# A change to a kernel

A Trainium2 kernel in Tile. Each change is traced through the code before it is run; then its result is given, and at the end why.

## The inputs

The reference program's inputs, by name, type and shape:

~~~text
x: float32 [8, 112, 256]
ctx_512: float32 [8, 375, 128]
L0_attn_Wih_q: float32 [1024, 256]
L0_attn_Whh_q: float32 [1024, 256]
L0_attn_b_q: float32 [1024]
L0_attn_Wih_k: float32 [1024, 256]
L0_attn_Whh_k: float32 [1024, 256]
L0_attn_b_k: float32 [1024]
L0_attn_Wq1: float32 [64, 256]
L0_attn_bq1: float32 [64]
L0_attn_Wq2: float32 [1024, 64]
L0_attn_bq2: float32 [1024]
L0_attn_Wk1: float32 [64, 256]
L0_attn_bk1: float32 [64]
L0_attn_Wk2: float32 [256, 64]
L0_attn_bk2: float32 [256]
L0_attn_Wv: float32 [256, 256]
L0_attn_bv: float32 [256]
L0_attn_Wo: float32 [256, 1024]
L0_xattn_Wq: float32 [256, 256]
L0_xattn_bq: float32 [256]
L0_xattn_Wk: float32 [128, 256]
L0_xattn_bk: float32 [256]
L0_xattn_Wv: float32 [128, 256]
L0_xattn_bv: float32 [256]
L0_ffn_w_gate: int32 [768, 256]
L0_ffn_w_up: int32 [768, 256]
L0_ffn_w_down: int32 [256, 768]
L1_attn_Wq: float32 [256, 256]
L1_attn_bq: float32 [256]
L1_attn_Wk: float32 [256, 256]
L1_attn_bk: float32 [256]
L1_attn_Wv: float32 [256, 256]
L1_attn_bv: float32 [256]
L1_attn_Wo: float32 [256, 256]
L1_attn_bo: float32 [256]
L1_xattn_Wq: float32 [256, 256]
L1_xattn_bq: float32 [256]
L1_xattn_Wk: float32 [128, 256]
L1_xattn_bk: float32 [256]
L1_xattn_Wv: float32 [128, 256]
L1_xattn_bv: float32 [256]
L1_xattn_Wo: float32 [256, 256]
L1_xattn_bo: float32 [256]
L1_ffn_gate_w: float32 [9, 256]
L1_ffn_dyn_gate_w: float32 [8, 128, 256]
L1_ffn_dyn_up_w: float32 [8, 128, 256]
L1_ffn_dyn_down_w: float32 [8, 256, 128]
L1_ffn_sh_gate_w: float32 [1, 512, 256]
L1_ffn_sh_up_w: float32 [1, 512, 256]
L1_ffn_sh_down_w: float32 [1, 256, 512]
L2_attn_Wq: float32 [256, 1024]
L2_attn_Wk: float32 [256, 512]
L2_attn_Wv: float32 [256, 512]
L2_attn_Wo: float32 [1024, 256]
L2_xattn_ln1_g: float32 [256]
L2_xattn_ln1_b: float32 [256]
L2_xattn_ln2_g: float32 [256]
L2_xattn_ln2_b: float32 [256]
L2_xattn_a1_wq: float32 [16, 256, 32]
L2_xattn_a1_wk: float32 [16, 256, 32]
L2_xattn_a1_wv: float32 [16, 256, 32]
L2_xattn_a1_li1_w: float32 [512, 256]
L2_xattn_a1_li1_b: float32 [256]
L2_xattn_a1_lnx_g: float32 [256]
L2_xattn_a1_lnx_b: float32 [256]
L2_xattn_a1_lny_g: float32 [256]
L2_xattn_a1_lny_b: float32 [256]
L2_xattn_a1_ln3_g: float32 [256]
L2_xattn_a1_ln3_b: float32 [256]
L2_xattn_a1_li2_w: float32 [256, 1024]
L2_xattn_a1_li2_b: float32 [1024]
L2_xattn_a1_li3_w: float32 [1024, 256]
L2_xattn_a1_li3_b: float32 [256]
L2_xattn_a2_wq: float32 [16, 256, 32]
L2_xattn_a2_wk: float32 [16, 128, 32]
L2_xattn_a2_wv: float32 [16, 128, 32]
L2_xattn_a2_li1_w: float32 [512, 256]
L2_xattn_a2_li1_b: float32 [256]
L2_xattn_a2_lnx_g: float32 [256]
L2_xattn_a2_lnx_b: float32 [256]
L2_xattn_a2_lny_g: float32 [128]
L2_xattn_a2_lny_b: float32 [128]
L2_xattn_a2_ln3_g: float32 [256]
L2_xattn_a2_ln3_b: float32 [256]
L2_xattn_a2_li2_w: float32 [256, 1024]
L2_xattn_a2_li2_b: float32 [1024]
L2_xattn_a2_li3_w: float32 [1024, 256]
L2_xattn_a2_li3_b: float32 [256]
L2_ffn_w1_w: float32 [1024, 256]
L2_ffn_w1_s: float32 [1024]
L2_ffn_w2_w: float32 [1024, 256]
L2_ffn_w2_s: float32 [1024]
L2_ffn_h1_w: float32 [1024, 1024]
L2_ffn_h1_s: float32 [1024]
L2_ffn_h2_w: float32 [1024, 1024]
L2_ffn_h2_s: float32 [1024]
L2_ffn_w3_w: float32 [256, 1024]
L2_ffn_w3_s: float32 [256]
L3_attn_Wp: float32 [256, 40]
L3_attn_bp: float32 [40]
L3_attn_Wv: float32 [256, 256]
L3_attn_Wo: float32 [256, 256]
L3_xattn_Wq: float32 [256, 256]
L3_xattn_Wkv: float32 [512, 128]
L3_xattn_Wo: float32 [256, 256]
L3_ffn_gate_w: float32 [1024, 256]
L3_ffn_up_w: float32 [1024, 256]
L3_ffn_down_w: float32 [256, 1024]
L3_ffn_s_in: float32 [1]
L3_ffn_s_in_down: float32 [1]
~~~

## The kernel

This version passes the check below. Parts that the changes do not touch are left out, as marked.

~~~python
# ... lines 1 to 4 stand in the diff
from concourse import bass_isa, mybir
from concourse._compat import with_exitstack
F32 = mybir.dt.float32
I32 = mybir.dt.int32
BF16 = mybir.dt.bfloat16
I16 = mybir.dt.int16
AF = mybir.ActivationFunctionType
ALU = mybir.AluOpType
AX = mybir.AxisListType
ET = mybir.EngineType
PSUM = bass.MemoryType.PSUM
P = 128
S, NB, D = 112, 8, 256
T = S * NB
HT = T // 2
HB = NB // 2
CTX, CH, NCH, DC = 375, 125, 3, 128
COLS = 2048
NBUF = 8
NEG = -1.0e30
EPS = 1e-5
TINY = 1.1754944e-38
def _fm(w):
# ... lines 28 to 59 left out
def _weights(inp):
    def g(layer):
        return lambda name: inp[f"{layer}_{name}"]
# ... lines 63 to 163 left out
    for n in ("h1", "h2"):
        for j in range(4):
            blobs.append([(f"l2f_{n}_{j}", _fm(f(f"{n}_w")[256 * j : 256 * j + 256].T))])
    blobs.append([("l2f_w3", _fm(f("w3_w").T))])
    v2 = [(f"l2f_{n}_s", _col(f(f"{n}_s"))) for n in ("w1", "w2", "h1", "h2")]
    for pf in ("a1", "a2"):
        for n in ("lnx_g", "lnx_b", "lny_g", "lny_b", "ln3_g", "ln3_b", "li2_b"):
            v2.append((f"{pf}_{n}", _col(xa(f"{pf}_{n}"))))
# ... lines 172 to 194 left out
    return blobs, ints, raw, v0 + v1 + v2 + v3
# ... lines 196 to 222 left out
def _lay(parts, cols=None):
    at, where = 0, {}
    width = cols or sum(a.shape[1] for _, a in parts)
    out = np.zeros((P, width), np.float32)
    for name, a in parts:
        assert a.dtype == np.float32, name
        out[: a.shape[0], at : at + a.shape[1]] = a
        where[name] = (at, *a.shape)
        at += a.shape[1]
    assert at <= width
    return out, where, at
def _pack(inp):
    blobs, ints, raw, vec = _weights(inp)
    laid = [_lay(b, COLS) for b in blobs]
    where = {n: (i, *w) for i, (_, ws, _) in enumerate(laid) for n, w in ws.items()}
    v, vw, _ = _lay(vec)
    c, cw, _ = _lay(_constants())
    arrays = {
        "in_x": np.ascontiguousarray(inp["x"]),
        "in_ctx": np.ascontiguousarray(inp["ctx_512"].reshape(NB * NCH, CH, DC).swapaxes(0, 1)),
        "in_ctxT": np.ascontiguousarray(inp["ctx_512"].reshape(NB * CTX, DC).T),
        "in_w": np.stack([a for a, _, _ in laid]),
        "in_wint": np.stack(ints),
        "in_wq": np.stack(raw),
        "in_vec": v,
# ... lines 248 to 253 stand in the diff
        self.tiles, self.dead = [], 0
        self.load()
    def load(self):
        while len(self.tiles) < min(len(self.used), self.dead + NBUF):
            i = len(self.tiles)
            t = self.pool.tile([P, COLS], F32, tag="w", name=f"w{i}")
            n = self.used[i]
            self.nc.sync.dma_start(t[:, :n], self.src[i, :, :n])
            self.tiles.append(t)
    def done(self, name):
        self.dead = max(self.dead, self.where[name][0] + 1)
        self.load()
    def __call__(self, name, k=None):
        i, at, rows, cols = self.where[name]
        assert self.dead <= i < len(self.tiles), name
        ap = self.tiles[i][:rows, at : at + cols]
        return ap if k is None else ap.rearrange("p (k n) -> p k n", k=k)
class _Kernel:
    def __init__(self, ctx, tc, args, plan):
        self.tc, self.nc, self.args = tc, tc.nc, args
        nc = self.nc
        where, used, self.vw, self.cw = plan
        pool = ctx.enter_context(tc.tile_pool(name="keep", bufs=1))
        self.small = ctx.enter_context(tc.tile_pool(name="small", bufs=4))
# ... lines 278 to 285 left out
        self.vec = pool.tile([P, nv], F32, tag="vec", name="vec")
        nc.sync.dma_start(self.vec, args["in_vec"])
# ... lines 288 to 290 left out
        self.xn = pool.tile([P, NB, D], F32, tag="xn", name="xn")
        self.xnT = pool.tile([P, 2, T], F32, tag="xnT", name="xnT")
        self.ident = self.c("ident")
    def c(self, name):
        at, rows, cols = self.cw[name]
        return self.cst[:rows, at : at + cols]
    def v(self, name, i=0):
        at, rows, _ = self.vw[name]
        return self.vec[:rows, at + i : at + i + 1]
    def v8(self, name):
        at, rows, _ = self.vw[name]
        return self.vec[:rows, at : at + 8]
    def t(self, pool, shape, tag, dt=F32):
        self.n += 1
        return pool.tile(shape, dt, tag=tag, name=f"{tag}_{self.n}")
    def cp(self, out, in_):
        self.turn ^= 1
        if self.turn:
            self.nc.vector.tensor_copy(out, in_)
        else:
            self.nc.scalar.copy(out, in_)
    def mm(self, out, pairs):
# ... lines 313 to 332 stand in the diff
        st = self.t(small, [P, 24, 6], "st")
        mv = self.t(small, [P, 24, 2], "mv")
# ... lines 335 to 355 stand in the diff
                evac(self.turned(src, ps, kc, half, tag), kc, half)
# ... lines 357 to 363 stand in the diff
        tp = self.t(ps, [P, 512], tag)
        for j in range(HB):
            self.nc.tensor.transpose(
                tp[:, j * S : (j + 1) * S],
                src[:S, half * HB + j, kc * P : (kc + 1) * P],
                self.ident[:S, :S],
            )
        return tp[:, :HT]
    def tokens(self, b, src=None):
        src = self.xnT if src is None else src
        return [src[:, k, b * S : (b + 1) * S] for k in range(src.shape[1])]
    def add_to_x(self, b, ps, row=None):
        nc = self.nc
        if row is not None:
            nc.gpsimd.tensor_tensor(self.x[:S, b, :], self.x[:S, b, :], row[:S, :], ALU.add)
        nc.vector.tensor_tensor(self.x[:S, b, :], ps, self.x[:S, b, :], ALU.add)
    def softmax_rows(self, sc, work, heads, scale, mask=None):
        nc = self.nc
        e = self.t(work, [P, 4, S], "e")[:S, :heads, :]
        mx = self.t(self.small, [P, 4], "mx")[:S, :heads]
        src = sc
        if mask is not None:
# ... lines 386 to 391 left out
    def heads_T(self, e, work, ps, heads, mask=None):
# ... lines 393 to 397 left out
        src = tp[:S, : heads * S].rearrange("p (h s) -> p h s", h=heads)
        if mask is None:
            self.cp(eT, src)
# ... lines 401 to 408 left out
    def out_T(self, o, work, ps, cols):
        n = cols // P
        oT = self.t(work, [P, n, S], "oT")
        for c0 in range(0, n, 4):
# ... lines 413 to 419 left out
            self.cp(oT[:, c0 : c0 + m, :], tp[:, : m * S].rearrange("p (c s) -> p c s", c=m))
# ... lines 421 to 424 left out
        return out
    def self_psum(self, ctx):
        return ctx.enter_context(self.tc.tile_pool(name="ps_self", bufs=2, space=PSUM))
    def l0_attn(self):
        nc, tc, w = self.nc, self.tc, self.w
        with ExitStack() as outer:
            keep = outer.enter_context(tc.tile_pool(name="l0a", bufs=1))
            hs = self.t(keep, [P, 2, 2, NB, S], "hs")
            vv = self.t(keep, [P, NB, 4, 64], "vv")
            with tc.tile_pool(name="ps_l0a", bufs=2, space=PSUM) as ps, tc.tile_pool(name="l0a_x", bufs=1) as px:
                xs = self.t(px, [P, 2, S // 16, NB, 16], "xs")
                self.ln_T_mm(ps, xs)
                self.lstm(hs, xs, ps)
                w.done("l0a_b_k")
                wv = w("l0a_wv", 2)
                bv = w("l0a_bv").rearrange("p (h d) -> p h d", h=4)
                for b in range(NB):
                    pm = self.t(ps, [P, 512], "mm")[:S, :D]
                    self.mm(pm, [(x, wv[:, k, :]) for k, x in enumerate(self.tokens(b))])
                    nc.vector.tensor_tensor(
                        vv[:S, b], pm.rearrange("p (h d) -> p h d", h=4), bv[:S], ALU.add
                    )
            self.l0_attend(hs, vv)
        w.done("l0a_bv")
    def ln_T_mm(self, ps, xs):
        self.normalise(self.x, self.xn)
        for half in range(2):
            for kc in range(2):
                tp = self.t(ps, [P, 512], "mm")
                for j in range(HB):
                    self.nc.tensor.transpose(
                        tp[:, j * S : (j + 1) * S],
                        self.xn[:S, half * HB + j, kc * P : (kc + 1) * P],
                        self.ident[:S, :S],
                    )
                bs = slice(half * HB, (half + 1) * HB)
                self.nc.vector.tensor_copy(
                    xs[:, kc, :, bs, :].rearrange("p m b r -> p b m r"),
                    tp[:, :HT].rearrange("p (b m r) -> p b m r", b=HB, r=16),
                )
                self.nc.scalar.copy(self.xnT[:, kc, half * HT : (half + 1) * HT], tp[:, :HT])
    def lstm(self, hs, xs, ps0):
        nc, tc = self.nc, self.tc
        G = range(4)
        whh = [self.w("l0a_hh_q", 2), self.w("l0a_hh_k", 2)]
        wih = [self.w("l0a_ih_q", 2), self.w("l0a_ih_k", 2)]
        bias = [self.w("l0a_b_q"), self.w("l0a_b_k")]
        pick = self.c("pick").rearrange("p (r m) -> p r m", r=16)
        with tc.tile_pool(name="ps_lstm", bufs=2, space=PSUM) as ps, tc.tile_pool(
            name="lstm", bufs=2
        ) as work, tc.tile_pool(name="lstm_c", bufs=1) as cpool:
            xw = self.t(cpool, [P, 2, S // 16, 1024], "xw")
            cell = [self.t(cpool, [P, 64], f"cell{l}") for l in range(2)]
            def inputs(m, l, half):
                cols = slice(512 * half, 512 * half + 512)
                pm = self.t(ps0, [P, 512], "mm")
                steps = [xs[:, k, m, :, :].rearrange("p b r -> p (b r)") for k in range(2)]
                self.mm(pm, [(x, wih[l][:, k, cols]) for k, x in enumerate(steps)])
# ... lines 483 to 537 left out
    def l0_attend(self, hs, vv):
        nc, tc, w = self.nc, self.tc, self.w
        wo = w("l0a_wo", 8)
        with ExitStack() as ctx:
            acts = ctx.enter_context(tc.tile_pool(name="l0a_q", bufs=1))
# ... lines 543 to 554 left out
            def unit(half, l):
                bs = slice(half * HB, (half + 1) * HB)
# ... lines 557 to 559 left out
                self.mm(pm, [(w1[:, k, :], hs[:, l, k, bs, :].rearrange("p b t -> p (b t)")) for k in range(2)])
                hids[l] = self.t(acts, [P, HT], f"hid{name}")
                nc.scalar.activation(hids[l], pm, AF.Relu, bias=self.v(f"l0a_b{name}1"))
            def pair(half, l, c):
# ... lines 564 to 566 left out
                pms = [self.t(ps, [P, 512], "tr")[:, :HT] for _ in range(2)]
# ... lines 568 to 579 left out
            def score(b, p):
# ... lines 581 to 588 left out
                for i in range(4):
                    for r in range(2):
                        rows = slice(64 * r, 64 * r + 64)
                        nc.tensor.matmul(
                            scs[b, 2 * p + r][:, i, :], qT[rows, 4 * p + i, cols], kT[rows, p, cols],
# ... lines 594 to 608 left out
            def divide(b, g):
                hs4 = slice(4 * g, 4 * g + 4)
                ri = self.t(self.small, [P, 4], "ri4")[:S]
# ... lines 612 to 644 left out
            def prepare(half):
                for l in (0, 1):
                    unit(half, l)
                    yield
                pair(half, 1, 0)
                yield
                for c in range(4):
                    pair(half, 0, c)
                    yield
            with tc.manual_schedule(engines={ET.PE, ET.DVE, ET.Activation}):
                for _ in prepare(0):
                    pass
# ... lines 657 to 659 left out
                for i in range(n + 4):
# ... lines 661 to 679 left out
                    if i < 8:
                        next(later, None)
                    if 2 <= i < n + 2:
                        attend(*slots[i - 2])
    def divided(self, out, av, hd, factor=None):
        nc = self.nc
        n = out.shape[1]
        ri = self.t(self.small, [P, 16], "ri")[:S, :n]
# ... lines 688 to 693 left out
    def l0_xattn(self):
        nc, tc, w = self.nc, self.tc, self.w
        with ExitStack() as ctx:
            acts = ctx.enter_context(tc.tile_pool(name="l0x", bufs=1))
            work = ctx.enter_context(tc.tile_pool(name="l0x_w", bufs=2))
            ps = ctx.enter_context(tc.tile_pool(name="ps_l0x", bufs=2, space=PSUM))
            cx = self.t(acts, [P, NB * NCH, DC], "cx")
            nc.sync.dma_start(cx[:CH], self.args["in_ctx"])
# ... lines 702 to 721 left out
            self.ln_T(ps)
            qT = self.t(acts, [P, T], "qT")
            rows = self.t(acts, [P, NB], "rows")[:S]
            for half in range(2):
                cols = slice(half * HT, (half + 1) * HT)
                pm = self.t(ps, [P, 512], "mm")[:, :HT]
                self.mm(pm, [(m[:, k, :], self.xnT[:, k, cols]) for k in range(2)])
# ... lines 729 to 732 left out
            nc.vector.tensor_scalar(rows, pm, qk, None, ALU.add)
# ... lines 734 to 737 left out
            def exponent(b):
                row = rows[:, b : b + 1]
                nm = self.t(self.small, [P, 1], "nm")[:S]
# ... lines 741 to 743 left out
                sus[b] = self.t(self.small, [P, 1], "su")[:S]
                nc.scalar.activation(es[b], scs.pop(b), AF.Exp, bias=nm, accum_out=sus[b])
            def turn(b):
                e = es.pop(b)
                tp = self.t(ps, [P, 512], "tr")
                for c in range(NCH):
                    nc.tensor.transpose(
                        tp[:CH, c * S : (c + 1) * S], e[:, c * CH : (c + 1) * CH], self.ident[:S, :S]
                    )
                eTs[b] = self.t(work, [P, NCH, S], "xeT")[:CH]
                nc.scalar.copy(eTs[b], tp[:CH, : NCH * S].rearrange("p (c s) -> p c s", c=NCH))
                ris[b] = self.t(self.small, [P, 1], "ri1")[:S]
                nc.vector.reciprocal(ris[b], sus.pop(b))
            def attend(b):
                eT = eTs.pop(b)
                av = self.t(ps, [P, 512], "av")[:, :S]
                self.mm(av, [(cx[:CH, b * NCH + c, :], eT[:, c, :]) for c in range(NCH)])
                oTs[b] = self.t(work, [P, S], "oT")
                nc.vector.tensor_copy(oTs[b], av)
                nc.gpsimd.tensor_tensor(self.x[:S, b, :], self.x[:S, b, :], bv[:S, :], ALU.add)
            def result(b):
                pm = self.t(ps, [P, 512], "mm")[:S, :D]
                self.mm(pm, [(oTs.pop(b), wv)])
# ... lines 767 to 777 stand in the diff
        with ExitStack() as ctx:
            wp = ctx.enter_context(tc.tile_pool(name="l0f_w", bufs=1))
            acts = ctx.enter_context(tc.tile_pool(name="l0f", bufs=2))
            ps = ctx.enter_context(tc.tile_pool(name="ps_l0f", bufs=2, space=PSUM))
            ws = []
            for i in range(3):
                wi = self.t(wp, [P, 1536], f"wi{i}", I32)
                nc.gpsimd.dma_start(wi, self.args["in_wint"][i])
                wf = self.t(wp, [P, 1536], f"wf{i}")
                nc.vector.tensor_scalar(wf, wi, 1.0 / 127.0, None, ALU.mult)
# ... lines 788 to 794 stand in the diff
                    gu = self.gate_up(ps, wg, wu, slice(c * P, (c + 1) * P), half)
                    sg = self.t(acts, [P, HT], "sg")
                    nc.scalar.activation(sg, gu[:, 0, :HT], AF.Silu)
                    nc.vector.tensor_tensor(hT[:, c, :], gu[:, 1, :HT], sg, ALU.mult)
                self.ffn_out(ps, hT, [wd[:, c, :] for c in range(6)], half)
    def gate_up(self, ps, wg, wu, cols, half):
        gu = self.t(ps, [P, 2, 512], "gu")
        toks = slice(half * HT, (half + 1) * HT)
        for i, m in enumerate((wg, wu)):
            self.mm(gu[:, i, :HT], [(m[:, k, cols], self.xnT[:, k, toks]) for k in range(2)])
        return gu
    def ffn_out(self, ps, hT, wd, half):
        for j in range(HB):
            pm = self.t(ps, [P, 512], "mm")[:S, :D]
            self.mm(pm, [(hT[:, c, j * S : (j + 1) * S], m) for c, m in enumerate(wd)])
            self.add_to_x(half * HB + j, pm)
    def head_scores(self, ps, q, k, hd):
        sc = [self.t(ps, [P, 512], f"s{j}")[:S, : 4 * S].rearrange("p (c t) -> p c t", c=4) for j in range(4)]
        for c in range(4):
            for j in range(4):
                r = slice(32 * j, 32 * j + hd)
                self.mm(sc[j][:, c, :], [(q(r, c), k(r, c))])
        return sc
# ... lines 818 to 836 left out
    def l1_attn(self):
# ... lines 838 to 840 left out
        with ExitStack() as ctx:
            acts = ctx.enter_context(tc.tile_pool(name="l1a", bufs=1))
# ... lines 843 to 853 left out
            def query_key(half, c, which):
# ... lines 855 to 857 left out
                self.mm(pm, [(m[:, k, c * P : (c + 1) * P], self.xnT[:, k, cols]) for k in range(2)])
                nc.vector.tensor_scalar(out[:, c, cols], pm, self.v(f"l1a_b{name}", c), scale, ALU.add, ALU.mult)
            def value(b):
# ... lines 861 to 883 left out
            def attend(b):
# ... lines 885 to 894 left out
                ri = self.t(self.small, [P, 16], "xri")[:S]
# ... lines 896 to 908 left out
            self.ln_T(ps, 0, "mm")
# ... lines 910 to 912 left out
            value(0)
            self.ln_T(ps, 1, "mm")
            with tc.manual_schedule(engines={ET.PE, ET.DVE, ET.Activation}):
                for b in range(NB):
# ... lines 917 to 920 left out
                    if b + 1 < NB:
                        value(b + 1)
# ... lines 923 to 934 left out
    def cross(self, name, cT, qsrc, wq, wk, wv, wo, hd, scale, finish, ctx, bq=None, bk=None, bv=None):
        nc, tc = self.nc, self.tc
        acts = ctx.enter_context(tc.tile_pool(name=f"{name}_q", bufs=1))
        work = ctx.enter_context(tc.tile_pool(name=f"{name}_w", bufs=2))
        ps1 = ctx.enter_context(tc.tile_pool(name=f"ps1_{name}", bufs=1, space=PSUM))
        ps = ctx.enter_context(tc.tile_pool(name=f"ps_{name}", bufs=2, space=PSUM))
        ps4 = ctx.enter_context(tc.tile_pool(name=f"ps4_{name}", bufs=4, space=PSUM))
        values = [self.t(acts, [P, NCH, 16, 32], f"xv{i}") for i in range(2)]
        dense = hd == 16
        nk = 2 if dense else 4
        if dense:
            for v in values:
                nc.gpsimd.memset(v, 0.0)
                nc.gpsimd.memset(v[:CH, :, :, hd : hd + 1], 1.0)
# ... lines 949 to 958 left out
        def value(b, i):
            pm = self.t(ps1, [P, 512], "mm")[:CH, : 16 * hd]
            at = b * CTX + i * CH
            self.mm(pm, [(cT[:, at : at + CH], wv)])
            src, dst = pm.rearrange("p (h d) -> p h d", h=16), values[b % 2][:CH, i, :, :hd]
            if bv is None:
                nc.vector.tensor_copy(dst, src)
            else:
                nc.vector.tensor_tensor(dst, src, bv[:CH].rearrange("p (h d) -> p h d", h=16), ALU.add)
        qT = self.t(acts, [P, 4, T], "qT")
        def query(half, c):
            cols = slice(half * HT, (half + 1) * HT)
            pm = self.t(ps1, [P, 512], "mm")[:, :HT]
            self.mm(pm, [(wq[:, k, c * P : (c + 1) * P], self.xnT[:, k, cols]) for k in range(2)])
# ... lines 973 to 977 left out
        def score(b, c):
            toks = slice(b * S, (b + 1) * S)
            es[b, c] = [self.t(ps4, [P, 512], "sc")[:S, :CTX] for _ in range(4)]
# ... lines 981 to 983 left out
        def exponent(b, c):
            if c == 0 and not dense:
                sums[b] = self.t(self.small, [P, 16], "xsu")[:S]
            for j, sc in enumerate(es[b, c]):
                nm = self.t(self.small, [P, 1], f"xnm{j}")[:S]
# ... lines 989 to 996 left out
        def turn(b, c, j):
            tp = self.t(ps, [P, 512], "tr")
            e = es[b, c][j]
            for i in range(NCH):
                nc.tensor.transpose(
                    tp[:CH, i * S : (i + 1) * S], e[:, i * CH : (i + 1) * CH], self.ident[:S, :S]
                )
            eT = self.t(work, [P, NCH, S], f"xeT{j}")[:CH]
            src = tp[:CH, : NCH * S].rearrange("p (c s) -> p c s", c=NCH)
# ... lines 1006 to 1010 left out
        def attend(b, c):
            if c == 0:
                avs[b] = self.t(ps1, [P, 512], "av")
            for i in range(NCH):
                for j in range(4):
                    nc.tensor.matmul(
                        avs[b][32 * j : 32 * j + 32, c * S : (c + 1) * S],
                        values[b % 2][:CH, i, 4 * c + j, :],
                        eTs[b, c, j][:, i, :],
                        start=i == 0,
                        stop=i == NCH - 1,
# ... lines 1022 to 1026 left out
        def summed(b):
# ... lines 1028 to 1031 left out
            ri = self.t(self.small, [P, 16], "xri")[:S]
# ... lines 1033 to 1050 left out
        for i in range(NCH):
            value(0, i)
# ... lines 1053 to 1056 left out
        steps = [(b, c) for b in range(NB) for c in range(4)]
        with tc.manual_schedule(engines={ET.PE, ET.DVE, ET.Activation}):
            score(0, 0)
            exponent(0, 0)
            for n, (b, c) in enumerate(steps):
# ... lines 1062 to 1069 left out
                if n + 1 < len(steps):
                    score(*steps[n + 1])
                turn(b, c, 3)
                if n + 1 < len(steps):
                    exponent(*steps[n + 1])
                if c < 3 and b + 1 < NB:
                    value(b + 1, c)
# ... lines 1077 to 1090 left out
    def l1_xattn(self):
        w = self.w
        bo = w("l1x_bo")
        with ExitStack() as ctx:
            self.cross(
                "l1x", self.ctxT, self.ln_T, w("l1x_wq", 2), w("l1x_wk"), w("l1x_wv"), w("l1x_wo", 4), 16, 0.25,
# ... lines 1097 to 1100 left out
    def l1_ffn(self):
        nc, tc, w = self.nc, self.tc, self.w
        with ExitStack() as ctx:
            acts = ctx.enter_context(tc.tile_pool(name="l1f", bufs=1))
            work = ctx.enter_context(tc.tile_pool(name="l1f_w", bufs=2))
            ps = ctx.enter_context(tc.tile_pool(name="ps_l1f", bufs=2, space=PSUM))
            self.ln_T(ps)
            route = self.route(ps, acts)
            gw = next(route)
# ... lines 1110 to 1116 left out
            def weights(half, gw):
# ... lines 1118 to 1124 left out
                for c in range(9):
                    yield
# ... lines 1127 to 1130 left out
            steps = []
            with tc.manual_schedule(engines={ET.PE, ET.DVE, ET.Activation}):
                for half in range(2):
                    for c in range(12):
# ... lines 1135 to 1137 left out
                        if gw is None:
                            gw = next(route)
                        elif not steps:
                            steps = [weights(0, gw), weights(1, gw)]
                        nc.vector.tensor_tensor(hTs[half][:, c, :], gu[:, 1, :HT], sg, ALU.mult)
                        for _ in range(2):
                            if steps:
                                next(steps[0], None)
                for half in range(2):
                    for _ in steps[half]:
                        pass
                    for j in range(HB):
                        pm = self.t(ps, [P, 512], "mm")[:S, :D]
                        self.mm(pm, [(hTs[half][:, c, j * S : (j + 1) * S], m) for c, m in enumerate(down)])
                        if half == 0:
                            for _ in range(4):
                                next(steps[1], None)
                        self.add_to_x(half * HB + j, pm)
        w.done("l1f_down1")
    def route(self, ps, pool):
# ... lines 1158 to 1170 left out
        yield
# ... lines 1172 to 1178 left out
        yield
# ... lines 1180 to 1190 left out
        yield
        left, ab, rw = t3("left"), t3("ab"), t3("rw")
# ... lines 1193 to 1195 left out
        for r in range(4):
# ... lines 1197 to 1212 left out
            yield
# ... lines 1214 to 1216 left out
            if r:
                tt(mu, mu, ok[:, :, r - 1], ALU.mult)
                tt(ex, sel, bc(mu), ALU.mult)
                tt(rw, rw, ex, ALU.add)
            else:
                tt(rw, sel, bc(mu), ALU.mult)
# ... lines 1223 to 1226 left out
            yield
        nc.vector.tensor_reduce(su, rw, AX.X, ALU.add)
        nc.vector.reciprocal(su, su)
        tt(rw, rw, bc(su), ALU.mult)
        mk, before = t3("mk", 9), t3("before")
        nc.vector.memset(mk[:, :, 8:9], 1.0)
        md = mk[:, :, 0:8]
        nc.vector.tensor_scalar(md, rw, 0.0, None, ALU.is_gt)
        nc.vector.memset(before[:, 0, :], 0.0)
        yield
        for b in range(1, NB):
            tt(before[:, b, :], before[:, b - 1, :], mk[:, b - 1, 0:8], ALU.add)
        yield
# ... lines 1240 to 1251 left out
        yield
# ... lines 1253 to 1256 left out
        tt(rw, rw, bc(su), ALU.mult)
        tt(ml[:, :, 0:8], rw, md, ALU.mult)
        yield ml
    def l2_attn(self):
# ... lines 1261 to 1264 left out
        with ExitStack() as ctx:
            acts = ctx.enter_context(tc.tile_pool(name="l2a", bufs=1))
            work = ctx.enter_context(tc.tile_pool(name="l2a_w", bufs=2))
            ps = self.self_psum(ctx)
            self.ln_T(ps)
            for half in range(2):
# ... lines 1271 to 1273 left out
                for out, m, n in ((qT, wq, 8), (kT, wk, 4)):
                    for c in range(n):
                        pm = self.t(ps, [P, 512], "mm")[:, :HT]
                        self.mm(pm, [(m[:, k, c * P : (c + 1) * P], self.xnT[:, k, toks]) for k in range(2)])
                        src = pm.rearrange("p (b s) -> p b s", b=HB)
                        dst = out[:, c, :].rearrange("p (b s) -> p b s", b=HB)
# ... lines 1280 to 1285 left out
                        nc.vector.tensor_tensor(dst, src, cos, ALU.mult)
                        nc.gpsimd.tensor_tensor(dst, dst, rot, ALU.add)
                for j in range(HB):
# ... lines 1289 to 1293 left out
                    self.cp(vb[:S], pm.rearrange("p (h d) -> p h d", h=4))
                    o = self.t(work, [P, 8, P], "o")
                    for g in range(2):
                        hs = range(g * 4, g * 4 + 4)
                        sc = self.scores(ps, [(qT[:, h, cols], kT[:, h // 2, cols]) for h in hs])
                        e = self.softmax_rows(sc, work, 4, scale, self.c("causal"))
                        ri = self.row_sums(e, 4)
                        eT = self.heads_T(e, work, ps, 4)
                        av = self.t(ps, [P, 512], "av")[:S].rearrange("p (h d) -> p h d", h=4)
                        for i, h in enumerate(hs):
                            self.mm(av[:, i, :], [(eT[:, i, :], vb[:S, h // 2, :])])
                        nc.vector.tensor_tensor(
                            o[:S, g * 4 : g * 4 + 4, :], av, ri[:, :, None].to_broadcast([S, 4, P]), ALU.mult
                        )
                    oT = self.out_T(o.rearrange("p h d -> p (h d)"), work, ps, 1024)
                    self.add_to_x(b, self.project(ps, b, oT, wo))
        w.done("l2a_wo")
    def row_sums(self, e, heads):
        ri = self.t(self.small, [P, 4], "rsum")[:S, :heads]
        self.nc.vector.tensor_reduce(ri, e, AX.X, ALU.add)
        self.nc.vector.reciprocal(ri, ri)
        return ri
    def affine_norm(self, src, dst, g, bias, half, twice=False):
        nc = self.nc
        bs = slice(half * HB, (half + 1) * HB)
        self.normalise(src[:, bs, :], dst[:, bs, :], n=HB, twice=twice)
        for b in range(half * HB, (half + 1) * HB):
            on = nc.gpsimd if b % 2 else nc.vector
            on.tensor_tensor(dst[:S, b, :], dst[:S, b, :], g[:S, :], ALU.mult)
            on.tensor_tensor(dst[:S, b, :], dst[:S, b, :], bias[:S, :], ALU.add)
        self.normalise(dst[:, bs, :], self.xn[:, bs, :], n=HB)
    def affine_T(self, out, pf, ln):
        def evac(tp, kc, half):
            self.nc.vector.tensor_scalar(
                out[:, kc, half * HT : (half + 1) * HT], tp,
                self.v(f"{pf}_{ln}_g", kc), self.v(f"{pf}_{ln}_b", kc), ALU.mult, ALU.add,
            )
        return evac
    def l2_xattn(self):
        nc, tc, w = self.nc, self.tc, self.w
        with ExitStack() as outer:
            keep = outer.enter_context(tc.tile_pool(name="l2x", bufs=1))
            x1 = self.t(keep, [P, NB, D], "x1")
            xo = self.t(keep, [P, NB, D], "xo")
            g, bias = w("l2x_ln1_g"), w("l2x_ln1_b")
            self.a1_attend(x1, xo, lambda half: self.affine_norm(self.x, x1, g, bias, half, twice=True))
            yT = self.t(outer.enter_context(tc.tile_pool(name="a2", bufs=1)), [P, NB * CTX], "yT")
            with tc.tile_pool(name="a2_c", bufs=1) as pool:
                cx = self.t(pool, [P, NB * NCH, DC], "cx")
                nc.sync.dma_start(cx[:CH], self.args["in_ctx"])
                self.mha_mlp("a1", xo, lambda ps, half: self.ctx_norm(cx, yT, ps, half))
            for b in range(NB):
                nc.vector.tensor_tensor(xo[:S, b, :], xo[:S, b, :], x1[:S, b, :], ALU.add)
            w.done("a1_li3")
            g2, bias2 = w("l2x_ln2_g"), w("l2x_ln2_b")
            self.a2_attend(x1, xo, yT, lambda half: self.affine_norm(xo, x1, g2, bias2, half))
            self.mha_mlp("a2", xo)
            for b in range(NB):
                nc.vector.tensor_tensor(self.x[:S, b, :], self.x[:S, b, :], x1[:S, b, :], ALU.add)
                nc.vector.tensor_tensor(self.x[:S, b, :], self.x[:S, b, :], xo[:S, b, :], ALU.add)
            w.done("a2_li3")
    def attended(self, xo, x1, bias, b, ps):
        nc = self.nc
        nc.gpsimd.tensor_tensor(xo[:S, b, :], x1[:S, b, :], bias[:S, :], ALU.add)
        nc.vector.tensor_tensor(xo[:S, b, :], ps, xo[:S, b, :], ALU.add)
    def a1_attend(self, x1, xo, norm):
# ... lines 1360 to 1363 left out
        with ExitStack() as ctx:
            acts = ctx.enter_context(tc.tile_pool(name="a1", bufs=1))
# ... lines 1366 to 1372 left out
            ex, ey = self.affine_T(self.xnT, "a1", "lnx"), self.affine_T(ynT, "a1", "lny")
            def both(tp, kc, half):
                ex(tp, kc, half)
                ey(tp, kc, half)
            def query_key(half, c, which):
                cols = slice(half * HT, (half + 1) * HT)
                out, m, src = ((qT, wq, self.xnT), (kT, wk, ynT))[which]
# ... lines 1380 to 1383 left out
            def value(b):
# ... lines 1385 to 1437 left out
            def result(b):
                oT = oTs.pop(b)
                self.attended(xo, x1, w("a1_li1_b"), b, self.project(ps1, b, [oT[:, c, :] for c in range(4)], li1))
            norm(0)
            self.transposed(self.xn, ps1, both, (0,))
# ... lines 1443 to 1445 left out
            value(0)
            norm(1)
            self.transposed(self.xn, ps1, both, (1,))
            with tc.manual_schedule(engines={ET.PE, ET.DVE, ET.Activation}):
                for b in range(NB):
                    score(b)
                    if b < 4:
                        query_key(1, b, 0)
                    if b > 0:
                        denominators(b - 1)
                    if b > 1:
                        result(b - 2)
                    shifted(b)
                    if b < 4:
                        query_key(1, b, 1)
                    exponent(b)
                    if b > 0:
                        attend(b - 1)
                    if b + 1 < NB:
                        value(b + 1)
                denominators(NB - 1)
                result(NB - 2)
                attend(NB - 1)
                result(NB - 1)
    def ctx_norm(self, cx, yT, ps, step):
        if step == 0:
            self.normalise(cx, cx, CH, NB * NCH)
            return
        for b in range(NB):
            tp = self.t(ps, [P, 512], "tr")
            for c in range(NCH):
                self.nc.tensor.transpose(
                    tp[:, c * CH : (c + 1) * CH], cx[:CH, b * NCH + c, :], self.ident[:CH, :CH]
                )
            self.nc.vector.tensor_scalar(
                yT[:, b * CTX : (b + 1) * CTX], tp[:, :CTX],
                self.v("a2_lny_g"), self.v("a2_lny_b"), ALU.mult, ALU.add,
            )
    def a2_attend(self, x1, xo, yT, norm):
        w = self.w
        evac = self.affine_T(self.xnT, "a2", "lnx")
        def tokens(ps, half):
            norm(half)
            self.transposed(self.xn, ps, evac, (half,))
        with ExitStack() as ctx:
            self.cross(
                "a2", yT, tokens, w("a2_wq", 2), w("a2_wk"), w("a2_wv"), w("a2_li1", 4), 32, float(32**-0.5),
                lambda b, ps: self.attended(xo, x1, w("a2_li1_b"), b, ps), ctx,
            )
    def mha_mlp(self, pf, xo, meanwhile=None):
        nc, tc, w = self.nc, self.tc, self.w
        li2, li3, b3 = w(f"{pf}_li2", 2), w(f"{pf}_li3", 8), w(f"{pf}_li3_b")
        with ExitStack() as ctx:
            acts = ctx.enter_context(tc.tile_pool(name=f"{pf}_m", bufs=2))
            ps = ctx.enter_context(tc.tile_pool(name=f"ps_{pf}m", bufs=2, space=PSUM))
            for half in range(2):
                bs = slice(half * HB, (half + 1) * HB)
                self.normalise(xo[:, bs, :], self.xn[:, bs, :], n=HB)
                self.transposed(self.xn, ps, self.affine_T(self.xnT, pf, "ln3"), (half,))
            for half in range(2):
                toks = slice(half * HT, (half + 1) * HT)
                hT = self.t(acts, [P, 8, HT], "hT")
                for c in range(8):
                    pm = self.t(ps, [P, 512], "mm")[:, :HT]
                    self.mm(pm, [(li2[:, k, c * P : (c + 1) * P], self.xnT[:, k, toks]) for k in range(2)])
                    nc.scalar.activation(hT[:, c, :], pm, AF.Gelu, bias=self.v(f"{pf}_li2_b", c))
                if meanwhile:
                    meanwhile(ps, half)
                for j in range(HB):
                    b = half * HB + j
                    pm = self.t(ps, [P, 512], "mm2")[:S, :D]
                    self.mm(pm, [(hT[:, c, j * S : (j + 1) * S], li3[:, c, :]) for c in range(8)])
                    nc.gpsimd.tensor_tensor(xo[:S, b, :], xo[:S, b, :], b3[:S, :], ALU.add)
                    nc.vector.tensor_tensor(xo[:S, b, :], pm, xo[:S, b, :], ALU.add)
    def open_l3(self, ctx):
        pool = ctx.enter_context(self.tc.tile_pool(name="keep_l3", bufs=1))
        self.ident16 = self.t(pool, [P, P], "ident16", BF16)
        self.nc.vector.tensor_copy(self.ident16, self.ident)
        self.wq = [self.t(pool, [P, 2048], f"wq{i}", BF16) for i in range(3)]
        self.igs = self.t(pool, [P, 4], "igs")
    def l2_ffn(self):
        nc, tc, w = self.nc, self.tc, self.w
        with ExitStack() as ctx:
            acts = ctx.enter_context(tc.tile_pool(name="l2f", bufs=2))
# ... lines 1530 to 1533 left out
            next(l3)
            self.ln_T(ps)
# ... lines 1536 to 1547 left out
            for n in ("h1", "h2"):
                src, hT = hT, self.t(acts, [P, 8, T], "hT")
                for j in range(4):
                    m = w(f"l2f_{n}_{j}", 8)
# ... lines 1552 to 1558 left out
                    w.done(f"l2f_{n}_{j}")
                    if j % 2:
                        next(l3, None)
# ... lines 1562 to 1569 left out
    def l3_attn(self):
# ... lines 1571 to 1574 left out
        with ExitStack() as ctx:
            acts = ctx.enter_context(tc.tile_pool(name="l3a", bufs=1))
# ... lines 1577 to 1606 left out
            def nodes_T(b, on):
# ... lines 1608 to 1614 left out
                dst = nT[:, :, b * S : (b + 1) * S]
                on(dst, tp[:, : 4 * S].rearrange("p (c s) -> p c s", c=4))
            vbs, sTs, eTs, avs, oTs = {}, {}, {}, {}, {}
            def value(b):
# ... lines 1619 to 1662 left out
            self.ln_T(ps, 0, "mm")
            paths(0)
            tree(0)
            self.ln_T(ps, 1, "mm")
            for b in range(HB):
                nodes_T(b, self.cp)
            value(0)
            with tc.manual_schedule(engines={ET.PE, ET.DVE, ET.Activation}):
                for b in range(NB):
# ... lines 1672 to 1681 left out
                    if b + 1 < NB:
                        value(b + 1)
# ... lines 1684 to 1692 left out
    def l3_xattn(self):
        w = self.w
        with ExitStack() as ctx:
            self.cross(
                "l3x", self.ctxT, self.ln_T, w("l3x_wq", 2), w("l3x_wk"), w("l3x_wv"), w("l3x_wo", 4), 16, 0.25,
# ... lines 1698 to 1700 left out
    def block_max(self, pool, src, rows, n, row):
        nb, k = n // 16, row // 16
        e, a = 16, src.rearrange("p (r e k) -> p r e k", e=16, k=k)
        while e > 1:
            e //= 2
            out = self.t(pool, [P, nb * e], f"qm{nb * e}")[:rows]
# ... lines 1707 to 1710 left out
    def quantise(self, pool, src, dst, rows, n, row, gs, amax=None, mag=None):
# ... lines 1712 to 1715 left out
        def bc(a):
            return a.rearrange("p (r k) -> p r k", k=k)[:, :, None, :].to_broadcast([rows, nb // k, 16, k])
        def sm(tag, dt=F32):
            return self.t(pool, [P, nb], f"q{tag}{nb}", dt)[:rows]
        if amax is None:
            amax = self.block_max(pool, mag, rows, n, row)
            yield
# ... lines 1723 to 1735 left out
        yield
        a = self.t(pool, [P, n], f"qa{n}")[:rows]
        b, m = (self.t(pool, [P, n], f"q{i}{n}", BF16)[:rows] for i in "bp")
        nc.vector.tensor_tensor(wide(a), wide(src), bc(z), ALU.mult)
        yield
        high = a.bitcast(I16).rearrange("p (n two) -> p n two", two=2)[:, :, 1]
        nc.vector.tensor_scalar(b.bitcast(I16), high, 1, None, ALU.bitwise_or)
        yield
# ... lines 1744 to 1746 left out
        yield
        nc.vector.tensor_tensor(b, b, m, ALU.add)
        nc.vector.tensor_tensor(b, b, m, ALU.subtract)
        yield
        for at in range(0, n, 1024):
            part = slice(at, at + 1024)
            half = s16[:, at // 16 : at // 16 + 64].rearrange("p (r k) -> p r k", k=k)
            nc.vector.tensor_tensor(
                wide(dst[:, part]), wide(b[:, part]),
                half[:, :, None, :].to_broadcast([rows, 64 // k, 16, k]), ALU.mult,
            )
            yield
    def l3_weights(self, pool, ps):
# ... lines 1760 to 1764 left out
        def rounded(i, nk, no):
# ... lines 1766 to 1779 left out
            for h in range(2):
                cols = slice(h * 1024, (h + 1) * 1024)
                am = amax[:, h * 64 : (h + 1) * 64]
                for _ in self.quantise(pool, raws[i][:, cols], flat[:, cols], P, 1024, nk * P, gs, am):
                    pass
        def turned(i, nk, no):
            out = self.wq[i].rearrange("p (k n) -> p k n", k=nk)
            for k in range(nk):
                tp = self.t(ps, [P, 1024], "tr", BF16)
                for o in range(no):
                    nc.tensor.transpose(tp[:, o * P : (o + 1) * P], wqs[i][:, o, k * P : (k + 1) * P], self.ident16)
                nc.vector.tensor_copy(out[:, k, :], tp[:, : no * P])
        sizes = ((2, 8), (2, 8), (8, 2))
        loaded(0)
        yield
        for i in range(4):
            if i > 0:
                turned(i - 1, *sizes[i - 1])
            if i < 3:
                rounded(i, *sizes[i])
            if i < 2:
                loaded(i + 1)
            yield
    def l3_ffn(self):
        nc, tc = self.nc, self.tc
        g, u = (m.rearrange("p (k n) -> p k n", k=2) for m in self.wq[:2])
        d = self.wq[2].rearrange("p (k n) -> p k n", k=8)
        with ExitStack() as ctx:
            acts = ctx.enter_context(tc.tile_pool(name="l3f", bufs=1))
            pool = ctx.enter_context(tc.tile_pool(name="l3f_x", bufs=1))
            work = ctx.enter_context(tc.tile_pool(name="l3f_h", bufs=2))
            ps = ctx.enter_context(tc.tile_pool(name="ps_l3f", bufs=2, space=PSUM))
            s_in, s_down = self.v("l3f_s_in"), self.v("l3f_s_in_down")
            sc = self.t(acts, [P, 3], "sc")
            inv = self.t(acts, [P, 2], "inv")
            nc.vector.reciprocal(inv[:, 0:1], s_in)
            nc.vector.reciprocal(inv[:, 1:2], s_down)
            for i, j in enumerate((0, 0, 1)):
                nc.vector.tensor_tensor(sc[:, i : i + 1], self.igs[:, i : i + 1], inv[:, j : j + 1], ALU.mult)
            xq = self.t(acts, [P, NB, D], "xq", BF16)
            xqT = self.t(acts, [P, 2, T], "xqT", BF16)
# ... lines 1821 to 1827 stand in the diff
                        self.x[:S, b0 + j, :].rearrange("p (k e) -> p k e", e=16),
                        mv[:S, j, 0:1], rs[:, j : j + 1], ALU.subtract, ALU.mult,
                    )
                flat = [a[:S, bs, :].rearrange("p b d -> p (b d)") for a in (self.xn, xq)]
                mag = self.t(pool, [P, 2, 1024], "mag")[:S, 0, :]
                nc.scalar.activation(mag, flat[0], AF.Abs)
                for _ in self.quantise(pool, *flat, S, HB * D, D, s_in[:S], mag=mag):
                    pass
                tp = self.t(ps, [P, 2, HT], "tr16", BF16)
                for kc in range(2):
                    for j in range(HB):
                        nc.tensor.transpose(
                            tp[:, kc, j * S : (j + 1) * S],
                            xq[:S, b0 + j, kc * P : (kc + 1) * P],
                            self.ident16[:S, :S],
                        )
                nc.scalar.copy(xqT[:, :, half * HT : (half + 1) * HT], tp)
            hids, mags, ys = {}, {}, {}
            def hidden(b0):
                hids[b0] = self.t(work, [P, 2, 1024], "hid")[:S]
                mags[b0] = self.t(pool, [P, 2, 1024], "mag")[:S]
                for j in range(2):
                    xb = self.tokens(b0 + j, xqT)
                    for i in range(2):
# ... lines 1852 to 1861 left out
                        yield
# ... lines 1863 to 1873 left out
            with tc.manual_schedule(engines={ET.PE, ET.DVE, ET.Activation}):
                for _ in hidden(0):
                    pass
                for b0 in range(0, NB, 2):
# ... lines 1878 to 1881 left out
                    for step, _ in enumerate(self.quantise(pool, *flat, S, 2048, 1024, s_down[:S], mag=mag)):
# ... lines 1883 to 1885 left out
                        if step >= 2:
                            next(later, None)
# ... lines 1888 to 1905 left out
def kernel(**inputs):
    import concourse.bacc as _bacc
    from concourse.bass_utils import run_bass_kernel_spmd as _run
# ... lines 1909 to 1919 left out
~~~

## The check

Each version is built for the chip and then run in the instruction-level simulator with its race detector on. The run must end, and the outputs must be finite and agree with the reference within bounds. A version can fail by a data race, a semaphore race, a deadlock, NaN or inf, wrong values, a read of memory that it has not written, or a refusal by the build. The simulator fills memory that was never written with NaN and refuses most reads of bytes that still belong to an earlier tile. Tile gives a tile its slot at its first write; tiles of one tag take their slots in the order in which the code first writes them, while other ready work may be reordered; a deadlock over slots is found when the kernel is built.

## Change 1, to the kernel above

~~~diff
--- before.py
+++ after.py
@@ -1,4 +1,5 @@
 from contextlib import ExitStack
+from itertools import islice
 import numpy as np
 import concourse.bass as bass
 import concourse.tile as tile
@@ -248,6 +249,12 @@
         "in_const": c,
     }
     return arrays, (where, [n for _, _, n in laid], vw, cw)
+def drain(steps):
+    while True:
+        try:
+            next(steps)
+        except StopIteration as stop:
+            return stop.value
 class _Ring:
     def __init__(self, nc, pool, src, where, used):
         self.nc, self.pool, self.src, self.where, self.used = nc, pool, src, where, used
@@ -313,20 +320,22 @@
         for i, (lhsT, rhs) in enumerate(pairs):
             self.nc.tensor.matmul(out, lhsT, rhs, start=i == 0, stop=i == len(pairs) - 1)
     def rsqrt(self, var, rows, n):
-        nc, small = self.nc, self.small
-        va, r0, w, p, rs = (self.t(small, [P, 24], tag)[:rows, :n] for tag in ("va", "r0", "rw", "rp", "rs"))
-        vec = nc.vector
+        va, r0, w, p, rs = (self.t(self.small, [P, 24], tag)[:rows, :n] for tag in ("va", "r0", "rw", "rp", "rs"))
+        vec = self.nc.vector
         vec.tensor_scalar(va, var, EPS, None, ALU.add)
         vec.tensor_scalar(r0.bitcast(I32), va.bitcast(I32), 1, None, ALU.logical_shift_right)
         vec.tensor_scalar(r0.bitcast(I32), r0.bitcast(I32), -1.0, float(0x5F300000), ALU.mult, ALU.add)
+        yield
         root = 0.446405130**0.5
         vec.scalar_tensor_tensor(w, r0, root, va, ALU.mult, ALU.mult)
         vec.tensor_tensor(w, w, r0, ALU.mult)
         vec.scalar_tensor_tensor(p, w, -1.38883461 / root, w, ALU.add, ALU.mult)
+        yield
         vec.scalar_tensor_tensor(p, p, 1.94247540, r0, ALU.add, ALU.mult)
         vec.scalar_tensor_tensor(w, p, -0.5, va, ALU.mult, ALU.mult)
         vec.tensor_tensor(w, w, p, ALU.mult)
         vec.scalar_tensor_tensor(rs, w, 1.5, p, ALU.add, ALU.mult)
+        yield
         return rs
     def stats(self, src, rows, n, twice=False):
         nc, small = self.nc, self.small
@@ -335,21 +344,25 @@
         for i in range(n):
             nc.vector.bn_stats(st[:rows, i, :], src[:rows, i, :])
             nc.vector.bn_aggr(mv[:rows, i, :], st[:rows, i, :])
+            yield
         var = mv[:rows, :n, 1]
-        rs = self.rsqrt(var, rows, n)
+        rs = yield from self.rsqrt(var, rows, n)
         if twice:
             v2 = self.t(small, [P, 24], "v2")[:rows, :n]
             nc.vector.tensor_tensor(v2, rs, rs, ALU.mult)
             nc.vector.tensor_tensor(v2, v2, var, ALU.mult)
-            nc.vector.tensor_tensor(rs, rs, self.rsqrt(v2, rows, n), ALU.mult)
+            r2 = yield from self.rsqrt(v2, rows, n)
+            nc.vector.tensor_tensor(rs, rs, r2, ALU.mult)
         return mv, rs
     def normalise(self, src, dst, rows=S, n=NB, twice=False):
-        mv, rs = self.stats(src, rows, n, twice)
+        mv, rs = yield from self.stats(src, rows, n, twice)
         for i in range(n):
             self.nc.vector.tensor_scalar(
                 dst[:rows, i, :], src[:rows, i, :], mv[:rows, i, 0:1], rs[:, i : i + 1],
                 ALU.subtract, ALU.mult,
             )
+            if i % 2:
+                yield
     def transposed(self, src, ps, evac, halves=(0, 1), tag="tr"):
         for half in halves:
             for kc in range(2):
@@ -357,7 +370,7 @@
     def ln_T(self, ps, half=None, tag="tr"):
         for h in (0, 1) if half is None else (half,):
             bs = slice(h * HB, (h + 1) * HB)
-            self.normalise(self.x[:, bs, :], self.xn[:, bs, :], n=HB)
+            drain(self.normalise(self.x[:, bs, :], self.xn[:, bs, :], n=HB))
             for kc in range(2):
                 self.cp(self.xnT[:, kc, h * HT : (h + 1) * HT], self.turned(self.xn, ps, kc, h, tag))
     def turned(self, src, ps, kc, half, tag="tr"):
@@ -767,11 +780,16 @@
                 nc.vector.scalar_tensor_tensor(
                     self.x[:S, b, :], pm, ris.pop(b), self.x[:S, b, :], ALU.mult, ALU.add
                 )
+            following = self.normalise(self.x[:, :HB, :], self.xn[:, :HB, :], n=HB)
             with tc.manual_schedule(engines={ET.PE, ET.DVE, ET.Activation}):
                 for i in range(NB + 3):
                     for stage, b in ((score, i), (turn, i - 1), (attend, i - 2), (exponent, i), (result, i - 3)):
                         if 0 <= b < NB:
                             stage(b)
+                    if i >= NB - 1:
+                        for _ in islice(following, 3):
+                            pass
+                drain(following)
         w.done("l0a_wo")
     def l0_ffn(self):
         nc, tc = self.nc, self.tc
@@ -788,7 +806,9 @@
                 ws.append(wf)
             wg, wu = (x.rearrange("p (k n) -> p k n", k=2) for x in ws[:2])
             wd = ws[2].rearrange("p (k n) -> p k n", k=6)
-            self.ln_T(ps)
+            for kc in range(2):
+                self.cp(self.xnT[:, kc, :HT], self.turned(self.xn, ps, kc, 0))
+            self.ln_T(ps, 1)
             for half in range(2):
                 hT = self.t(acts, [P, 6, HT], "hT")
                 for c in range(6):
@@ -1821,7 +1841,7 @@
             for half in range(2):
                 b0 = half * HB
                 bs = slice(b0, b0 + HB)
-                mv, rs = self.stats(self.x[:, bs, :], S, HB)
+                mv, rs = drain(self.stats(self.x[:, bs, :], S, HB))
                 for j in range(HB):
                     nc.vector.tensor_scalar(
                         self.xn[:S, b0 + j, :].rearrange("p (e k) -> p k e", e=16),
~~~

### Trace

1. The diff, in order.
   - The import of `islice`, and a new `drain(steps)` that calls `next` until `StopIteration` and returns `stop.value`.
   - `rsqrt` gains three `yield`s. It writes the tags `va`, `r0`, `rw`, `rp`, `rs` of pool `small`.
   - `stats` gains a `yield` per group and `yield from` around `rsqrt`. It writes `st` and `mv`.
   - `normalise` gains `yield from self.stats(...)` and a `yield` on odd `i`. It writes `dst`.
   - `ln_T` wraps `normalise` in `drain`.
   - `l0_xattn` creates `following` over `x[:, :HB]` and `xn[:, :HB]`, steps it in the tail trips, then drains it.
   - `l0_ffn` turns half 0 directly and calls `self.ln_T(ps, 1)`.
   - `l3_ffn` drains `stats`.

2. `drain` and the return values. `rsqrt` ends with `return rs`, so `rs = yield from self.rsqrt(...)` receives the tile. `stats` ends with `return mv, rs`, so `mv, rs = drain(self.stats(...))` in `l3_ffn` receives the pair. With `twice`, `r2` is taken before the multiply into `rs`, as the old nested call did. The arithmetic instructions keep their order and operands, all on `nc.vector` over SBUF tiles. This closes.

3. The stepping in `l0_xattn`. With n = HB = 4 the generator yields 4 times in `stats`, 3 in `rsqrt` and 2 in `normalise` (i = 1 and 3), 9 in all. The loop runs i = 0..10 and steps when i >= 7.
   - i = 7 takes 3 steps: groups 0, 1, 2.
   - i = 8 takes 3: group 3 and two parts of `rsqrt`.
   - i = 9 takes 3: the last part of `rsqrt`, then normalised groups 0,1 and 2,3.
   - i = 10: `islice` meets `StopIteration` and the inner loop ends quietly. `drain(following)` then gets `StopIteration` at once and returns None, which nobody uses.

4. Does `following` read `x` before it is final? `result(b)` runs at trip b + 3, so `result(3)` is issued at i = 6, and i = 7 issues `result(4)` before the stepping. The statistics read only `x[:, 0..3]`. The GpSimd bias add of group 3 is in `attend(3)` at i = 5. Both writers precede the readers in program order, and Tile draws the cross-engine waits from tile accesses. No stale half is read.

5. Is `xn[:, :4]` still needed when it is overwritten at i = 9? In `l0_xattn` its earlier readers are the transposes of `self.ln_T(ps)`, traced before the loop. The loop stages printed use `es`, `cx`, `eTs` and `oTs`. The write therefore has a WAR dependency on finished transposes only. The tiles of `small` have 4 buffers per tag, and `following` takes one of each of `st`, `mv`, `va`, `r0`, `rw`, `rp`, `rs`; the printed stages take `nm`, `su` and `ri1`, so the slot order is not crossed.

6. `l0_ffn`. Half 0 now reads `xn[:, 0..3]` through `self.turned(self.xn, ps, kc, 0)` for kc = 0, 1 and copies [128, 448] into `xnT[:, kc, :HT]`. A bank holds 512 fp32, and 4 * 112 = 448 fits. `x` is not changed between the end of `l0_xattn` and here in the printed lines. `ln_T(ps, 1)` does the second half through `drain`. The same values result, given that `following` ran.

7. A `def` containing `yield` no longer executes when called: it returns an object. So which callers of `normalise` and `stats` exist, and does each iterate the result? The printed callers are:
   - `ln_T`: drained by the diff.
   - `l0_xattn`: stepped and drained.
   - `l3_ffn`: `stats` drained.
   - `ln_T_mm`: `self.normalise(self.x, self.xn)`, a bare statement that no hunk touches.
   - `affine_norm`: two bare calls, `self.normalise(src[:, bs, :], dst[:, bs, :], n=HB, twice=twice)` and one from `dst` into `self.xn`.
   - `ctx_norm`: `self.normalise(cx, cx, CH, NB * NCH)`, bare.
   - `mha_mlp`: `self.normalise(xo[:, bs, :], self.xn[:, bs, :], n=HB)`, bare.

   The hunks jump from `ln_T` to old line 767, so none of these five calls is altered.

8. Follow `ln_T_mm`, called from `l0_attn`. The bare call creates a generator, which is discarded. No `bn_stats`, no `rsqrt` and no `tensor_scalar` into `xn` is emitted. Next come half = 0, kc = 0, j = 0: `self.nc.tensor.transpose(tp[:, 0:112], self.xn[:S, 0, 0:128], self.ident[:S, :S])`. Who wrote `xn[:112, 0, 0:128]`? `__init__` only makes the tile with `pool.tile([P, NB, D], ...)`, and no write follows it there. Lines 288 to 290 stand before the tile exists. The next printed writer is `ln_T` in `l0_xattn`, after `l0_attn` by the layer numbering. A middle trip (half 0, kc 1, j 2) reads `xn[:112, 2, 128:256]`, and the last (half 1, kc 1, j 3) reads `xn[:112, 7, 128:256]`; neither has a writer. All 16 transposes read a tile that has not had its first write. The driver lines 1888 to 1905 are left out, but the old code needed no prior content in `xn`.

9. The other bare calls, briefly. In `affine_norm`, `x1` is a fresh tile, and `on.tensor_tensor(dst[:S, b, :], dst[:S, b, :], g[:S, :], ALU.mult)` reads it before any write. In `ctx_norm`, `cx` holds raw context, so `yT` would be finite but unnormalised. In `mha_mlp`, `xn` would be stale and its values wrong. All of these come later than layer 0.

10. How does the first fault show? The read in `ln_T_mm` is of never-written memory on every schedule. If the read were let through, the NaN fill would pass through the transposes, so a NaN report is the second possibility. The tail interleaving and the `l0_ffn` split hold. The forecast is a failure at the first layer, on a read of `xn` that nothing has written, ahead of the wrong values of layer 2.

Verdict before the run: it reads memory that it has not written, or goes out of bounds (chance of passing: 3 in 100).

### Result

The version produced NaN or inf.

~~~text
NonfiniteError: mm_4_102 has 57344 nan elements, 100%
~~~

## Trying a fix

Step 8 found it. `mm_4_102` is the first `tp` of `ln_T_mm`, after `hs`, `vv` and `xs`; 57344 is 128 * 448, with `HT` 448. An eager `normalise` over a separate generator mends all five bare calls, and any likely left-out caller, at once.

~~~diff
--- before.py
+++ after.py
@@ -356,4 +356,6 @@
         return mv, rs
     def normalise(self, src, dst, rows=S, n=NB, twice=False):
+        drain(self.normalising(src, dst, rows, n, twice))
+    def normalising(self, src, dst, rows=S, n=NB, twice=False):
         mv, rs = yield from self.stats(src, rows, n, twice)
         for i in range(n):
@@ -371,5 +373,5 @@
         for h in (0, 1) if half is None else (half,):
             bs = slice(h * HB, (h + 1) * HB)
-            drain(self.normalise(self.x[:, bs, :], self.xn[:, bs, :], n=HB))
+            self.normalise(self.x[:, bs, :], self.xn[:, bs, :], n=HB)
             for kc in range(2):
                 self.cp(self.xnT[:, kc, h * HT : (h + 1) * HT], self.turned(self.xn, ps, kc, h, tag))
@@ -781,5 +783,5 @@
                     self.x[:S, b, :], pm, ris.pop(b), self.x[:S, b, :], ALU.mult, ALU.add
                 )
-            following = self.normalise(self.x[:, :HB, :], self.xn[:, :HB, :], n=HB)
+            following = self.normalising(self.x[:, :HB, :], self.xn[:, :HB, :], n=HB)
             with tc.manual_schedule(engines={ET.PE, ET.DVE, ET.Activation}):
                 for i in range(NB + 3):
~~~

Every plain `normalise` call again emits its statistics and its writes before its readers, and only `following` stays stepwise. Against the kernel before the change, no tile or byte is added. The risk left is what the first fault hid: the tail interleaving under `manual_schedule`, the split in `l0_ffn`, or a left-out caller of `stats` or `rsqrt`. The slots of `small` are taken once per tag there, and the writers of `x` come first, so a pass is likely. Chance of passing: 91 in 100.

The patched version passed the check.

The run confirms that plain `normalise` calls work with the tail stepping and the `l0_ffn` split in place; it proves no hunk alone, and the patched version was not run on a chip. The patch cures the fault and gives up no overlap. Naming `mm_4_102` as the first `tp` takes `self.n` to start at 0, a left-out line, so it is only likely. The left-out callers of `normalise` are a guess too.

## Why change 1 failed

By Python's rule, calling a function whose body contains `yield` only makes a generator object. A bare statement that discards the object therefore emits no instruction of the body. Before the change `normalise` was a plain function, which protected its bare callers.

A chip would be harmed too: the instructions are missing from the program, so layer 0 would transpose whatever `xn` holds instead of normalised `x`.

The trace in hindsight. Steps 7 and 8 decided it and hold: five bare calls, and 2 * 2 * 4 = 16 transposes of an unwritten `xn`. The reason that closes step 7, the jump to old line 767, covers only the call in `ln_T_mm`; the other four stand between the hunks at old lines 788 and 1821, so they are untouched all the same. Step 10 is false where it forecasts that the failure shows "on a read of `xn` that nothing has written": the run reported NaN, which step 10 had ranked second.

The all-NaN tile agrees with step 8 that no left-out line had filled the part of `xn` which the first `tp` reads. The tail stepping (9 yields, spent at i = 7, 8, 9) and the `l0_ffn` split stay in the patched version, which passes. The further bare calls of step 9 are real omissions, and the eager `normalise` mends them; their failures were not run.

To carry over. When a change turns a helper into a generator, search for every call of it, in untouched lines too, and check that each is iterated to its end; a bare call emits nothing, so ask who then writes its output before the first read.
